# Overlapping the last head's value products with the start of the FFN: new bank rotation, order and waits at the attention/FFN boundary

A Trainium2 kernel in raw Bass, reviewed for correctness before it was run.

## The reference

~~~python
import numpy as np
import jax
import jax.numpy as jnp
def _softmax(x, axis=-1):
    return jax.nn.softmax(x, axis=axis)
def _gelu(x):
    return jax.nn.gelu(x, approximate=True)
def _silu(x):
    return jax.nn.silu(x)
def _sigmoid(x):
    return jax.nn.sigmoid(x)
def _layernorm(x, axis=-1, eps=1e-05):
    m = jnp.mean(x, axis=axis, keepdims=True)
    v = jnp.var(x, axis=axis, keepdims=True)
    return (x - m) / jnp.sqrt(v + eps)
def _scatter_add(tgt, idx, src, axis=0):
    return tgt.at[idx].add(src)
def _segment_sum(src, seg, n):
    return jax.ops.segment_sum(src, seg, n)
kernel_name = 'mk_prb_d1_jaxref_r8_f71899'
def setup_inputs(seed: int=0):
    np.random.seed(seed)
    _w = jnp.asarray
    def _L0_attn_setup():
        import jax, jax.numpy as jnp
        import numpy as np
        DIM = 256
        H = 16
        HKV = 4
        NREP = H // HKV
        ROPE_D = 64
        NOPE_D = 128
        V_D = 128
        QK_D = ROPE_D + NOPE_D
        KV_RANK = 64
        Q_RANK = 192
        B, T = (2, 256)
        def _rope_cache(seq_len, head_dim, dtype=jnp.float32):
            theta = 1.0 / 10000.0 ** (jnp.arange(0, head_dim, 2, dtype=dtype) / head_dim)
            pos = jnp.arange(seq_len, dtype=dtype)
            ang = jnp.outer(pos, theta)
            ang = jnp.concatenate([ang, ang], axis=-1)
            return (jnp.cos(ang), jnp.sin(ang))
        def _rotate_half(x):
            half = x.shape[-1] // 2
            return jnp.concatenate([-x[..., half:], x[..., :half]], axis=-1)
        def _apply_rope(x, cos, sin):
            return x * cos[None, :, None, :] + _rotate_half(x) * sin[None, :, None, :]
        key = jax.random.key(seed)
        ks = jax.random.split(key, 9)
        s = 0.02
        return {'x': jax.random.normal(ks[0], (B, T, DIM), jnp.float32), 'W_kv_down': jax.random.normal(ks[1], (DIM, KV_RANK), jnp.float32) * s, 'W_k_nope': jax.random.normal(ks[2], (KV_RANK, HKV * NOPE_D), jnp.float32) * s, 'W_k_rope': jax.random.normal(ks[3], (KV_RANK, HKV * ROPE_D), jnp.float32) * s, 'W_v': jax.random.normal(ks[4], (KV_RANK, HKV * V_D), jnp.float32) * s, 'W_q_down': jax.random.normal(ks[5], (DIM, Q_RANK), jnp.float32) * s, 'W_q_nope': jax.random.normal(ks[6], (Q_RANK, H * NOPE_D), jnp.float32) * s, 'W_q_rope': jax.random.normal(ks[7], (Q_RANK, H * ROPE_D), jnp.float32) * s, 'W_o': jax.random.normal(ks[8], (H * V_D, DIM), jnp.float32) * s}
    _L0_attn_in = _L0_attn_setup()
    def _L0_ffn_setup():
        import jax, jax.numpy as jnp
        import numpy as np
        QMAX = 127.0
        EPS = 1e-08
        def _quant_per_tensor(x):
            scale = jnp.maximum(jnp.max(jnp.abs(x)) / QMAX, EPS)
            q = jnp.clip(jnp.round(x / scale), -QMAX, QMAX).astype(jnp.int8)
            return (q, scale)
        def _quant_per_channel(w):
            scale = jnp.maximum(jnp.max(jnp.abs(w), axis=1) / QMAX, EPS)
            q = jnp.clip(jnp.round(w / scale[:, None]), -QMAX, QMAX).astype(jnp.int8)
            return (q, scale)
        def _dyn_quant_linear(x, w, b):
            qx, sx = _quant_per_tensor(x)
            qw, sw = _quant_per_channel(w)
            acc = jnp.matmul(qx.astype(jnp.int32), qw.T.astype(jnp.int32))
            return acc.astype(jnp.float32) * (sx * sw) + b
        key = jax.random.key(seed)
        k1, k2, k3, k4, k5 = jax.random.split(key, 5)
        B, S, H, I = (4, 256, 256, 1024)
        hidden_state = jax.random.normal(k1, (B, S, H), dtype=jnp.float32)
        w1 = jax.random.normal(k2, (I, H), dtype=jnp.float32) * (1.0 / np.sqrt(H))
        b1 = jax.random.normal(k3, (I,), dtype=jnp.float32) * 0.02
        w2 = jax.random.normal(k4, (H, I), dtype=jnp.float32) * (1.0 / np.sqrt(I))
        b2 = jax.random.normal(k5, (H,), dtype=jnp.float32) * 0.02
        return {'hidden_state': hidden_state, 'w1': w1, 'b1': b1, 'w2': w2, 'b2': b2}
    _L0_ffn_in = _L0_ffn_setup()
    _d = {'L0_attn_x': _L0_attn_in['x'], 'L0_attn_W_kv_down': _L0_attn_in['W_kv_down'], 'L0_attn_W_k_nope': _L0_attn_in['W_k_nope'], 'L0_attn_W_k_rope': _L0_attn_in['W_k_rope'], 'L0_attn_W_v': _L0_attn_in['W_v'], 'L0_attn_W_q_down': _L0_attn_in['W_q_down'], 'L0_attn_W_q_nope': _L0_attn_in['W_q_nope'], 'L0_attn_W_q_rope': _L0_attn_in['W_q_rope'], 'L0_attn_W_o': _L0_attn_in['W_o'], 'L0_ffn_w1': _L0_ffn_in['w1'], 'L0_ffn_b1': _L0_ffn_in['b1'], 'L0_ffn_w2': _L0_ffn_in['w2'], 'L0_ffn_b2': _L0_ffn_in['b2']}
    _x0 = _d['L0_attn_x']
    _d['L0_attn_x'] = jax.random.normal(jax.random.fold_in(jax.random.key(seed), 1), (2, 1024, 256), dtype=_x0.dtype)
    del _x0
    return _d
def reference(L0_attn_x, L0_attn_W_kv_down, L0_attn_W_k_nope, L0_attn_W_k_rope, L0_attn_W_v, L0_attn_W_q_down, L0_attn_W_q_nope, L0_attn_W_q_rope, L0_attn_W_o, L0_ffn_w1, L0_ffn_b1, L0_ffn_w2, L0_ffn_b2):
    def _L0_attn_ref(x, W_kv_down, W_k_nope, W_k_rope, W_v, W_q_down, W_q_nope, W_q_rope, W_o):
        import jax, jax.numpy as jnp
        import numpy as np
        DIM = 256
        H = 16
        HKV = 4
        NREP = H // HKV
        ROPE_D = 64
        NOPE_D = 128
        V_D = 128
        QK_D = ROPE_D + NOPE_D
        KV_RANK = 64
        Q_RANK = 192
        B, T = (2, 256)
        def _rope_cache(seq_len, head_dim, dtype=jnp.float32):
            theta = 1.0 / 10000.0 ** (jnp.arange(0, head_dim, 2, dtype=dtype) / head_dim)
            pos = jnp.arange(seq_len, dtype=dtype)
            ang = jnp.outer(pos, theta)
            ang = jnp.concatenate([ang, ang], axis=-1)
            return (jnp.cos(ang), jnp.sin(ang))
        def _rotate_half(x):
            half = x.shape[-1] // 2
            return jnp.concatenate([-x[..., half:], x[..., :half]], axis=-1)
        def _apply_rope(x, cos, sin):
            return x * cos[None, :, None, :] + _rotate_half(x) * sin[None, :, None, :]
        Bx, Tx, _ = x.shape
        scale = 1.0 / np.sqrt(QK_D)
        kv_c = x @ W_kv_down
        k_nope = (kv_c @ W_k_nope).reshape(Bx, Tx, HKV, NOPE_D)
        k_rope = (kv_c @ W_k_rope).reshape(Bx, Tx, HKV, ROPE_D)
        v = (kv_c @ W_v).reshape(Bx, Tx, HKV, V_D)
        q_c = x @ W_q_down
        q_nope = (q_c @ W_q_nope).reshape(Bx, Tx, H, NOPE_D)
        q_rope = (q_c @ W_q_rope).reshape(Bx, Tx, H, ROPE_D)
        cos, sin = _rope_cache(Tx, ROPE_D, x.dtype)
        q_rope = _apply_rope(q_rope, cos, sin)
        k_rope = _apply_rope(k_rope, cos, sin)
        q = jnp.concatenate([q_nope, q_rope], axis=-1).transpose(0, 2, 1, 3)
        k = jnp.concatenate([k_nope, k_rope], axis=-1).transpose(0, 2, 1, 3)
        vh = v.transpose(0, 2, 1, 3)
        k = jnp.repeat(k, NREP, axis=1)
        vh = jnp.repeat(vh, NREP, axis=1)
        attn = jnp.einsum('bhqd,bhkd->bhqk', q, k) * scale
        causal = jnp.triu(jnp.ones((Tx, Tx), dtype=bool), k=1)
        attn = jnp.where(causal[None, None], -jnp.inf, attn)
        attn = jax.nn.softmax(attn, axis=-1)
        out = jnp.einsum('bhqk,bhkd->bhqd', attn, vh)
        out = out.transpose(0, 2, 1, 3).reshape(Bx, Tx, H * V_D)
        return out @ W_o
    def _L0_ffn_ref(hidden_state, w1, b1, w2, b2):
        import jax, jax.numpy as jnp
        import numpy as np
        QMAX = 127.0
        EPS = 1e-08
        def _quant_per_tensor(x):
            scale = jnp.maximum(jnp.max(jnp.abs(x)) / QMAX, EPS)
            q = jnp.clip(jnp.round(x / scale), -QMAX, QMAX).astype(jnp.int8)
            return (q, scale)
        def _quant_per_channel(w):
            scale = jnp.maximum(jnp.max(jnp.abs(w), axis=1) / QMAX, EPS)
            q = jnp.clip(jnp.round(w / scale[:, None]), -QMAX, QMAX).astype(jnp.int8)
            return (q, scale)
        def _dyn_quant_linear(x, w, b):
            qx, sx = _quant_per_tensor(x)
            qw, sw = _quant_per_channel(w)
            acc = jnp.matmul(qx.astype(jnp.int32), qw.T.astype(jnp.int32))
            return acc.astype(jnp.float32) * (sx * sw) + b
        h = _dyn_quant_linear(hidden_state, w1, b1)
        h = jax.nn.gelu(h, approximate=False)
        return _dyn_quant_linear(h, w2, b2)
    x = L0_attn_x
    xn = _layernorm(x, axis=-1)
    x = x + _L0_attn_ref(xn, L0_attn_W_kv_down, L0_attn_W_k_nope, L0_attn_W_k_rope, L0_attn_W_v, L0_attn_W_q_down, L0_attn_W_q_nope, L0_attn_W_q_rope, L0_attn_W_o) + _L0_ffn_ref(xn, L0_ffn_w1, L0_ffn_b1, L0_ffn_w2, L0_ffn_b2)
    return x
_drawn_inputs = setup_inputs
def setup_inputs(seed=0):
    import zlib
    import numpy as np
    out = dict(_drawn_inputs(seed))
    spreads = {}
    factors = {'L0_attn_W_kv_down': 8.0,
     'L0_attn_W_k_nope': 8.0,
     'L0_attn_W_k_rope': 8.0,
     'L0_attn_W_v': 8.0,
     'L0_attn_W_q_down': 8.0,
     'L0_attn_W_q_nope': 8.0,
     'L0_attn_W_q_rope': 8.0,
     'L0_attn_W_o': 8.0,
     'L0_ffn_b2': 29.0,
     'L0_ffn_b1': 64.0}
    for name, (base, spread) in spreads.items():
        noise = np.random.default_rng([zlib.crc32(name.encode()), seed]).standard_normal(out[name].shape)
        drawn = base * np.exp(spread * noise) if base else spread * noise
        out[name] = jnp.asarray(drawn.astype(out[name].dtype))
    for name, factor in factors.items():
        out[name] = (out[name] * factor).astype(out[name].dtype)
    return out
~~~

## The kernel before

This version passed the check below.

Parts that the change does not touch are left out, as marked.

~~~python
from contextlib import ExitStack
import concourse.bass as bass
from concourse import mybir
P = 128
B, T, D = 2, 1024, 256
H, HKV = 16, 4
ROPE, NOPE, VD = 64, 128, 128
LAT, QR = 64, 192
INNER = 1024
LN_EPS, Q_EPS, QMAX = 1e-5, 1e-8, 127.0
SCALE = float(ROPE + NOPE) ** -0.5
MAGIC = 12582912.0
MASKED = -1e30
LOWEST = -3e38
N = B * T
NT = T // P
TT = N // P
RES = 4
OUT_AT = {4: 0, 6: 1, 8: 2, 10: 3}
DVE_QUANT = {(0, 1), (1, 1)}
FFN_ORDER = [(1, c) for c in (2, 3, 4, 5, 6, 7, 0, 1)] + [(0, c) for c in range(8)]
FFN_BANKS = (0, 2, 5)
HALVES = (1, 0)
QUARTERS = tuple(2 * h + k for h in HALVES for k in range(2))
REP = H // HKV
STEPS = B * REP
CH = 512
VC = LAT + 1
F32, F32R, F16, BF16, U32 = (mybir.dt.float32, mybir.dt.float32r, mybir.dt.float16, mybir.dt.bfloat16,
                             mybir.dt.uint32)
ALU, ACT, AX = mybir.AluOpType, mybir.ActivationFunctionType, mybir.AxisListType
KEY_BANKS = ((0, 1), (2, 3))
WVO_BANKS = (5, 6, 5, 6)
UNITS = ((7,), (3,), (6,), (5, 1), (2,), (0, 4))
NS = len(UNITS)
WIDE = [P * sum(i + 1 for i in unit) for unit in UNITS]
LAST_OF = [sum(len(unit) for unit in UNITS[:u + 1]) for u in range(NS)]
COLS = {7: 0, 3: 4 * CH, 6: 2 * CH, 5: 0, 1: 6 * P, 2: 4 * CH, 0: 2 * CH, 4: 2 * CH + P}
FIRST_HEAD = 3 * CH + 3 * P
KEYS = {7: (CH, CH), 6: (CH, CH - P), 5: (CH, 2 * P), 4: (CH - P, 2 * P), 3: (CH,), 2: (CH - P,), 1: (2 * P,), 0: (2 * P,)}
VALUES_AT = {0: (0, 1), 1: (2,), 2: (3,), 3: (4,), 4: (5,)}
EXTRA = {0: [(0, "ka", 2), (2, "kb", 2)],
# ... lines 43 to 48 left out
STORED_IN = {n + 1: k for n, extra in EXTRA.items() for _, kind, k in extra if kind == "kb"}
LARGEST_AT = {(2, 1): 0, (2, 2): 1, (2, 3): 2, (2, 4): 3}
ROUND_AT = {(3, 0): 0, (3, 2): 1, (3, 4): 2, (3, 5): 3}
MISC_BASE = 4
LAST = HKV * STEPS
def misc_of(n):
    r, usual = n % REP, []
    if n + 2 < LAST:
        usual += [(2, "query", 0), (5, "query", 1)] if n == 1 else [(1, "query", 0), (4, "query", 1)]
    if n < LAST:
# ... lines 59 to 65 left out
MISC_AT = {(n, kind, k): i for i, (n, kind, k) in enumerate((n, kind, k) for n in range(LAST + 1)
                                                           for _, kind, k in misc_of(n))}
MISC_END = MISC_BASE + len(MISC_AT)
TURNS = [sum(kind == "turn" for m, kind, _ in MISC_AT if m < n) for n in range(LAST + 1)]
def misc_index(n, kind, k):
    return MISC_BASE + MISC_AT[n, kind, k]
ONE_BANK = MISC_BASE + sum(n == 0 for n, _, _ in MISC_AT)
BANK_OF = [7 if i < ONE_BANK or i >= MISC_END else 6 + i % 2 for i in range(MISC_END + 2)]
USERS_AHEAD = [BANK_OF[:i].count(b) for i, b in enumerate(BANK_OF)]
def build(nc, x, w_kv_down, w_k_nope, w_k_rope, w_v, w_q_down, w_q_nope, w_q_rope, w_o, w1, b1, w2, b2,
          cos_rows, sin_rows, out):
    with ExitStack() as ctx:
        def sb(name, shape, dt, where=ctx):
            return where.enter_context(nc.sbuf_tensor(name, shape, dt))
        def sem(name):
            return ctx.enter_context(nc.semaphore(name))
        wq_dram = nc.dram_tensor("wq_split", [H, P, 4 * P], F32).ap()
        kr_dram = nc.dram_tensor("k_rotated", [B, HKV, ROPE, 2, T], F32).ap()
# ... lines 84 to 95 left out
        ident = sb("ident", [P, P], BF16)
        identf = sb("identf", [P, P], F32)
        ones_b = sb("ones_b", [P, 2 * P + 8], BF16)
        onesf = sb("onesf", [P, P], F32)
        ffn_t = sb("ffn_t", [P, 2 * H * D], BF16)
        qx_t = ffn_t[:, 0:2 * N].rearrange("p (k n) -> p k n", k=2)
        w1_t = ffn_t[:, 2 * N:2 * N + 2 * INNER].rearrange("p (k n) -> p k n", k=2)
        w2_t = ffn_t[:, 2 * N + 2 * INNER:2 * N + 4 * INNER].rearrange("p (t n) -> p t n", n=D)
        wo_sb = ffn_t[:, :].bitcast(F32).rearrange("p (h n) -> p h n", n=D)
        small = sb("small", [P, 256], F32)
        sm = {}
        at = 0
        for name, w in (("mean_var", 2 * TT), ("var_eps", TT), ("rstd", TT), ("half", 4), ("rsx", 1), ("rw1s", 8), ("rw2s", 2), ("rkpow", 1), ("rsh", 1), ("tick", 1), ("xall", 1), ("sx", 1), ("w1s", 8),
                        ("w2s", 2), ("s1", 8), ("b1", 8), ("kmax", 2), ("kpow", 1), ("hmax", 16), ("hrow", 1),
                        ("hall", 1), ("sh", 1), ("mcol", 2 * NT), ("recip", 8), ("xrow", 1), ("gelu", 1), ("xmax", 4)):
            sm[name] = small[:, at:at + w]
            at += w
        assert at <= 256
        bnst = sb("bnst", [P, 4, 6], F32)
        psum = ctx.enter_context(nc.psum_tensor("psum", [P, 8 * CH], F32))
        bank = [psum[:, i * CH:(i + 1) * CH] for i in range(8)]
        rest_of_head, first_of_head = bank[5][:, 0:7 * VC], psum[:, FIRST_HEAD:FIRST_HEAD + VC]
        def misc_bank(idx):
            return bank[BANK_OF[idx]]
        keys_mem = ExitStack()
        ctx.enter_context(keys_mem)
        with ExitStack() as upper_rows_of_keys:
            q_swap = sb("q_swap", [ROPE, T], F32, upper_rows_of_keys)
        wkr_hi = sb("wkr_hi", [P, 2, HKV * ROPE], F32R, keys_mem)
        wkr_lo = sb("wkr_lo", [P, 2, HKV * ROPE], F32R, keys_mem)
        kt_a = [sb("kt_a0", [P, CH], F32, keys_mem)]
        kt_b = sb("kt_b", [P, CH], F32, keys_mem)
        k_split = [sb("k_split0", [P, 2, CH], F32R, keys_mem)]
        prep = ExitStack()
        ctx.enter_context(prep)
        wk_sb = sb("wk_sb", [LAT, HKV * NOPE], F32, prep)
        wv_sb = sb("wv_sb", [LAT, HKV * VD], F32, prep)
        wd = sb("wd", [P, 2, QR + LAT], F32, prep)
# ... lines 134 to 190 left out
        S = {n: sem(n) for n in names}
# ... lines 192 to 204 left out
        NPART = 4
        PT = TT // NPART
# ... lines 207 to 212 left out
        def _(sp):
# ... lines 214 to 274 left out
            def turn_unit(n, u):
                if n:
                    sp.wait_ge(S["pv_done"], NS * (n - 1) + u + 1)
                elif u == 5:
                    sp.wait_ge(S["kvt_psum"], 1)
                for h, done in enumerate(("hi_done", "lo_done")):
                    sp.wait_ge(S[done], NS * n + u + 1)
                    half = slice(h * WIDE[u] // P, (h + 1) * WIDE[u] // P)
                    sp.dma_start(pt[u][:, half, :], p_src[u][:, h, :], transpose=True).then_inc(p_in[u], 16)
            for g in range(HKV):
                for s in range(STEPS):
# ... lines 286 to 307 left out
                    if s % REP == REP - 1:
                        b = s // REP
                        sp.wait_ge(kr_stored[0], 16 * (2 * b + 1 if g == 0 else 2 * b + 5))
                        sp.wait_ge(S["score_done"], NS * (n + 1))
                        for k, dst in enumerate((k_hi[b], k_lo[b])):
                            sp.dma_start(dst[0:ROPE, :].bitcast(F32), kr_dram[b, g + 1, :, k, :]).then_inc(kr_in[b], 16)
# ... lines 314 to 317 left out
            sp.sem_inc(S["att_sp"], 1)
            sp.wait_ge(S["pv_done"], NS * LAST)
            for k in range(2):
                sp.dma_start(b2_row[:, k, :], b2.rearrange("(a n) -> a n", a=1).broadcast_to([P, D])).then_inc(S["b2_in"], 16)
# ... lines 322 to 328 left out
        def _(pool):
            pool.memset(identf[:, :], 0.0).then_inc(S["consts"], 1)
            pool.memset(ident[:, :], 0.0).then_inc(S["consts"], 1)
            pool.memset(cmask[:, :], 0.0).then_inc(S["consts"], 1)
# ... lines 333 to 365 left out
            HR = ROPE // 2
# ... lines 367 to 380 left out
            def split_query(n):
                if n >= 2:
                    pool.wait_ge(S["score_done"], NS * (n - 1))
                pool.tensor_copy(q_hi[n % 2][:, :], q_raw[n % 2][:, :]).then_inc(S["qhi_done"], 1)
                pool.wait_ge(S["qhi_done"], n + 1)
# ... lines 386 to 396 left out
            def weight_integers(k, w, q, tiles, name):
# ... lines 398 to 402 left out
                pool.wait_ge(S["w_rounded"], k + 1)
                pool.tensor_scalar(q, w, -MAGIC, None, ALU.add).then_inc(S[name], 1)
                pool.wait_ge(S[name], 1)
            for n in range(LAST):
# ... lines 407 to 412 left out
                if n == 1:
                    weight_integers(0, w1_sb, w1q, INNER // P, "w1q_done")
                    weight_integers(1, w2_sb, w2q, D // P, "w2q_done")
            pool.wait_ge(S["qlo_done"], LAST)
            pool.sem_inc(S["att_pool"], 1)
            pool.wait_ge(S["b2_in"], 32)
# ... lines 419 to 430 left out
        def _(act):
# ... lines 432 to 531 left out
            def latents_high(k, src):
                act.activation(kv_tok[:, 8 * k:8 * k + 8, 0:LAT], src.rearrange("p (t l) -> p t l", l=LAT), ACT.Copy)\
                   .then_inc(S["kvt_hi"], 1)
            def turn_high(pair, k, idx):
                act.wait_ge(S["misc_full"], idx + 1)
                act.activation(o_hi[pair][:, k * CH:(k + 1) * CH], misc_bank(idx), ACT.Copy).then_inc(S["o_hi_done"], 1)
            def exponentials(n, u):
# ... lines 539 to 553 left out
                ins.then_inc(S["exp_done"], 1)
            for n in range(LAST + 1):
                s = n % STEPS
                for j in range(NS):
                    if n < LAST:
                        exponentials(n, j)
                    if n == 0 and j < 4:
                        wvo_high(j)
                    if n == 0 and j == 4:
                        act.wait_ge(S["kvt_psum"], 1)
                        latents_high(0, bank[5])
                    for slot, kind, k in misc_of(n):
# ... lines 566 to 569 left out
                            query(n + 2, s + 2, idx, k)
                        elif kind in ("w", "x"):
                            turned_integers(kind, k, idx)
                        elif kind == "turn":
                            turn_high(1 if s % REP == 1 else 0, k, idx)
                        elif kind == "kb":
                            keys_high(k)
                        elif kind == "kv":
                            act.wait_ge(S["misc_full"], idx + 1)
                            latents_high(1, misc_bank(idx))
            act.activation(sm["gelu"], sm["half"][:, 0:1], ACT.Gelu)
            act.wait_ge(S["b1_in"], 16)
            for i in range(16):
                half, c = FFN_ORDER[i]
                act.wait_ge(S["f_psum"], i + 1)
                if i == 6:
                    for s in ("att_pool", "att_sp"):
                        act.wait_ge(S[s], 1)
                first = FFN_BANKS[i % 3] * CH
                act.activation(hid[:, half, c, :], psum[:, first:first + 2 * CH], ACT.Gelu,
                               scale=sm["s1"][:, c:c + 1], bias=sm["b1"][:, c:c + 1]).then_inc(S["f_gelu"], 1)
                if i < 2:
                    turn_high(1, i, MISC_END + i)
            for t in range(4):
                for hf in range(2):
                    if (t, hf) in DVE_QUANT:
                        continue
                    act.wait_ge(S["f_round"], 2 * t + hf + 1)
                    if t >= 2 and hf == 0:
                        act.wait_ge(S["f_out"], 2 * (t - 1))
                    cs = slice(4 * hf, 4 * hf + 4)
                    act.activation(hqs[t % 2][:, cs, :], hid_quarter(t)[:, cs, :], ACT.Copy, bias=-MAGIC)\
                       .then_inc(S["f_quant"], 1)
        @block.vector
        def _(dve):
            step = [0]
            def chained(ins):
                step[0] += 1
# ... lines 608 to 610 left out
            def statistics(t):
# ... lines 612 to 617 left out
                chained(ins)
                dve.tensor_scalar(sm["var_eps"][:, PT * t:PT * t + PT], mv[:, PT * t:PT * t + PT, 1], LN_EPS, None,
                                  ALU.add).then_inc(S["var_done"], 1)
            def layernorm(t):
                dve.wait_ge(S["rstd_done"], t + 1)
                for i in range(PT):
                    k = PT * t + i
                    ins = dve.tensor_scalar(acc[:, k, :], acc[:, k, :], mv[:, k, 0:1], sm["rstd"][:, k:k + 1],
                                            ALU.subtract, ALU.mult)
                ins.then_inc(S["xn_done"], 1)
            def swapped_key_weights():
# ... lines 629 to 664 left out
            def largest(t):
                dve.wait_ge(S["xn_done"], t + 1)
                dve.tensor_reduce(sm["xmax"][:, t:t + 1], acc[:, PT * t:PT * t + PT, :].rearrange("p t d -> p (t d)"),
                                  AX.X, ALU.max, apply_absolute_value=True).then_inc(S["xpart_done"], 1)
            def keys_products(n):
                cb = slice(n % 2 * CH, (n % 2 + 1) * CH)
                dve.wait_ge(S["kr_psum"], n + 1)
                if n >= 2:
                    dve.wait_ge(S["kr_lo"], n - 1)
                dve.tensor_tensor(kt_a[n % 2][:, :], bank[KEY_BANKS[n % 2][0]], cos_sb[:, cb], ALU.mult).then_inc(S["kr_ab"], 1)
                if n >= 1:
                    dve.wait_ge(S["kr_sum"], n)
                dve.tensor_tensor(kt_b[:, :], bank[KEY_BANKS[n % 2][1]], sin_sb[:, cb], ALU.mult).then_inc(S["kr_ab"], 1)
            layernorm(1)
            xt_low(0)
# ... lines 680 to 697 left out
            def latent_powers():
                chained(dve.tensor_reduce(sm["kmax"][LAT:P, 0:1], kv_f[LAT:P, :], AX.X, ALU.max, apply_absolute_value=True))
                chained(dve.tensor_scalar(sm["kmax"][LAT:P, 1:2], sm["kmax"][LAT:P, 0:1], 1e-30, None, ALU.max))
                chained(dve.tensor_single_scalar(sm["kpow"][LAT:P, :].bitcast(U32), sm["kmax"][LAT:P, 1:2].bitcast(U32),
                                                 0x7F800000, ALU.bitwise_and))
                chained(dve.tensor_copy(sm["kpow"][0:LAT, :], sm["kpow"][LAT:P, :]))
                chained(dve.reciprocal(sm["rkpow"][LAT:P, :], sm["kpow"][LAT:P, :]))
                dve.sem_inc(S["kv_scaled"], 1)
            def maxima(n, u):
                dve.wait_ge(S["score_done"], NS * n + u + 1)
                for i in UNITS[u]:
                    dve.tensor_reduce(sm["mcol"][:, NT * (n % 2) + i:NT * (n % 2) + i + 1],
                                      psum[:, COLS[i]:COLS[i] + (i + 1) * P], AX.X, ALU.max, negate=True)\
                       .then_inc(S["max_done"], 1)
            def low(n, u):
                o = COLS[UNITS[u][0]]
                dve.wait_ge(S["exp_done"], NS * n + u + 1)
                dve.tensor_tensor(p_src[u][:, 1, :], psum[:, o:o + WIDE[u]], p_src[u][:, 0, :], ALU.subtract)\
                   .then_inc(S["lo_done"], 1)
            def normalise(m, first):
                part = first_of_head if first else rest_of_head
                hb = part.rearrange("p (t c) -> p t c", c=VC)
                tiles, odd = (slice(0, 1) if first else slice(1, NT)), m % 2
                rc = sm["recip"][:, tiles]
                if first:
                    dve.wait_ge(S["pv_done"], NS * (m + 1))
                else:
                    dve.wait_ge(S["rest_done"], m + 1)
                dve.reciprocal(rc, hb[:, :, LAT]).then_inc(S["norm_step"], 1)
                dve.wait_ge(S["norm_step"], 2 * m + (2 if first else 1))
                if not first and odd == 0 and m >= 2:
                    dve.wait_ge(S["misc_full"], misc_index(m + 1, "turn", 0) + 1)
                dve.tensor_tensor(o_norm[:, tiles, LAT * odd:LAT * odd + LAT], hb[:, :, 0:LAT],
                                  rc.unsqueeze(2).broadcast_to([P, 1 if first else NT - 1, LAT]), ALU.mult)\
                   .then_inc(S["head_read"], 1)
            def turn_low(pair, k, nth, idx):
                dve.wait_ge(S["o_hi_done"], nth)
                c = slice(k * CH, (k + 1) * CH)
# ... lines 736 to 746 left out
            def latents_low(k, src):
                dve.wait_ge(S["kvt_hi"], k + 1)
                return dve.tensor_tensor(kv_tok[:, 8 * k:8 * k + 8, VC:VC + LAT], src.rearrange("p (t l) -> p t l", l=LAT),
                                         kv_tok[:, 8 * k:8 * k + 8, 0:LAT], ALU.subtract)
            def weight_largest(k):
                dve.wait_ge(S["w2_in" if k else "w1_in"], 16)
                name = "w1s" if k == 0 else "w2s"
                chained(dve.tensor_reduce(sm[name], w1_sb if k == 0 else w2_sb, AX.X, ALU.max, apply_absolute_value=True))
                chained(dve.tensor_scalar(sm[name], sm[name], 1.0 / QMAX, Q_EPS, ALU.mult, ALU.max))
                chained(dve.reciprocal(sm["r" + name], sm[name]))
                dve.sem_inc(S["w_scaled"], 1)
            def wvo_low(k):
                dve.wait_ge(S["wvo_hi_done"], k + 1)
                dve.scalar_tensor_tensor(out=wvo_lo[:, 2 * k:2 * k + 2, :],
                                         in0=bank[WVO_BANKS[k]].rearrange("p (h n) -> p h n", n=D),
                                         scalar=sm["kpow"], in1=wvo_hi[:, 2 * k:2 * k + 2, :],
                                         op0=ALU.mult, op1=ALU.subtract).then_inc(S["wvo_lo_done"], 1)
            def activation_scale(idx):
                dve.wait_ge(S["misc_full"], idx + 1)
                dve.tensor_reduce(sm["xall"], misc_bank(idx)[:, 0:P], AX.X, ALU.max).then_inc(misc_used(idx), 1)
                dve.wait_ge(misc_used(idx), USERS_AHEAD[idx] + 1)
                chained(dve.tensor_scalar(sm["sx"], sm["xall"], 1.0 / QMAX, Q_EPS, ALU.mult, ALU.max))
                dve.tensor_scalar(sm["s1"], sm["w1s"], sm["sx"], None, ALU.mult)
                chained(dve.reciprocal(sm["rsx"], sm["sx"]))
            def rotated_half(kind, n, idx):
                cb = slice(n % 2 * CH, (n % 2 + 1) * CH)
                dve.wait_ge(S["misc_full"], idx + 1)
                if kind == "ka":
                    dve.wait_ge(S["kr_lo"], n)
                    dve.tensor_tensor(kt_a[0][:, :], misc_bank(idx), cos_sb[:, cb], ALU.mult).then_inc(misc_used(idx), 1)
                else:
                    dve.wait_ge(S["kr_sum"], n)
                    dve.tensor_tensor(kt_b[:, :], misc_bank(idx), sin_sb[:, cb], ALU.mult).then_inc(misc_used(idx), 1)
                    dve.wait_ge(misc_used(idx), USERS_AHEAD[idx] + 1)
                    dve.tensor_tensor(kt_a[0][:, :], kt_a[0][:, :], kt_b[:, :], ALU.add).then_inc(S["kr_sum"], 1)
            def round_part(t):
                part = acc[:, PT * t:PT * (t + 1), :].rearrange("p t d -> p (t d)")
                dve.wait_ge(S["xt_psum"], 2 * NPART)
                dve.tensor_scalar(part, part, sm["rsx"], MAGIC, ALU.mult, ALU.add).then_inc(S["x_rounded"], 1)
            for n in range(LAST + 1):
                s, r = n % STEPS, n % REP
                for j in range(NS):
                    if n and j == NS - 1:
                        normalise(n - 1, False)
                    if n < LAST:
                        maxima(n, j)
                    if j and n < LAST:
                        low(n, j - 1)
                    elif n and j == 0:
                        low(n - 1, NS - 1)
                    if n >= 2 and j == 0:
                        normalise(n - 2, True)
                    if n == 0 and 0 < j < 5:
                        wvo_low(j - 1)
                    if n == 0 and j == 5:
                        latents_low(0, bank[5]).then_inc(S["kvt_lo"], 1)
                    if (n, j) in ((1, 1), (1, 4)):
                        weight_largest(j // 4)
# ... lines 805 to 809 left out
                    for slot, kind, k in misc_of(n):
                        if slot != j:
                            continue
                        if kind in ("ka", "kb"):
                            rotated_half(kind, k, misc_index(n, kind, k))
                        if kind == "xmax":
                            activation_scale(misc_index(n, kind, k))
                        if kind == "turn":
                            turn_low(1 if r == 1 else 0, k, TURNS[n] + 2 - k, misc_index(n, kind, k))
                        if kind == "out":
                            add_out(1 - s // REP, k, misc_index(n, kind, k))
                    if (n, j) in LARGEST_AT:
                        largest(LARGEST_AT[n, j])
                    if (n, j) in ROUND_AT:
                        round_part(ROUND_AT[n, j])
                    if (n, j) == max(LARGEST_AT):
                        dve.wait_ge(S["xpart_done"], NPART)
                        dve.tensor_reduce(sm["xrow"], sm["xmax"], AX.X, ALU.max).then_inc(S["xmax_done"], 1)
            normalise(LAST - 1, True)
            for k in range(2):
                dve.tensor_scalar(dg[:, k, :], identf[:, :], sm["w2s"][:, k:k + 1], None, ALU.mult).then_inc(S["f_dg"], 1)
            for i in range(16):
                dve.wait_ge(S["f_gelu"], i + 1)
                ins = dve.tensor_reduce(sm["hmax"][:, i:i + 1], hid[:, FFN_ORDER[i][0], FFN_ORDER[i][1], :], AX.X, ALU.max,
                                        apply_absolute_value=True)
                if i < 2:
                    turn_low(1, i, TURNS[LAST] + i + 1, MISC_END + i)
                if i in OUT_AT:
                    k = OUT_AT[i]
                    dve.wait_ge(S["f_att"], k + 1)
                    a = acc[:, NT + 2 * k:NT + 2 * k + 2, :]
                    dve.tensor_tensor(a, bank[(4, 7)[k % 2]].rearrange("p (t n) -> p t n", n=D), a, ALU.add)\
                       .then_inc(S["f_step"], 1)
            ins.then_inc(S["f_max"], 1)
            dve.wait_ge(S["f_max"], 1)
            dve.tensor_reduce(sm["hrow"], sm["hmax"], AX.X, ALU.max).then_inc(S["f_hrow"], 1)
            dve.wait_ge(S["f_hrow_spread"], 1)
            dve.tensor_reduce(sm["hall"], bank[6][:, 0:P], AX.X, ALU.max).then_inc(S["f_hall"], 1)
            dve.wait_ge(S["f_hall"], 1)
            dve.tensor_scalar(sm["sh"], sm["hall"], 1.0 / QMAX, Q_EPS, ALU.mult, ALU.max).then_inc(S["f_step"], 1)
            dve.wait_ge(S["f_step"], 5)
            dve.reciprocal(sm["rsh"], sm["sh"]).then_inc(S["f_step"], 1)
            dve.wait_ge(S["f_step"], 6)
            def result(u):
# ... lines 854 to 856 left out
                dve.tensor_tensor(res[u % RES][:, :, :], bank[u % 4].rearrange("p (t n) -> p t n", n=D), s2_row[:, :, :],
                                  ALU.mult).then_inc(S["f_mul"], 1)
            for t in range(4):
                for hf in range(2):
                    h = hid_quarter(t)[:, 4 * hf:4 * hf + 4, :]
                    dve.tensor_scalar(h, h, sm["rsh"], MAGIC, ALU.mult, ALU.add).then_inc(S["f_round"], 1)
                    if (t, hf) in DVE_QUANT:
                        dve.wait_ge(S["f_round"], 2 * t + hf + 1)
                        dve.tensor_scalar(hqs[t % 2][:, 4 * hf:4 * hf + 4, :], h, -MAGIC, None, ALU.add)\
                           .then_inc(S["f_quant_dve"], 1)
                if t == 0:
                    dve.wait_ge(S["f_dgps"], 1)
                    for k in range(2):
                        dve.tensor_scalar(s2_row[:, k, :], bank[7][:, 0:D], sm["sh"], None, ALU.mult).then_inc(S["f_s2"], 1)
                    dve.wait_ge(S["f_s2"], 2)
                if t == 2:
# ... lines 873 to 877 left out
        def _(pe):
            def mm(dst, lhs, rhs, start, stop, last=None):
                ins = pe.matmul(dst, lhs, rhs, start=start, stop=stop, skip_group_check=True)
                if last is not None:
# ... lines 882 to 998 left out
            def scores(n, u):
                b = (n % STEPS) // REP
                qh, ql = q_hi[n % 2], q_lo[n % 2]
                if NS * n + u >= 3:
                    pe.wait_ge(S["lo_done"], NS * n + u - 2)
                if u == 2 and n >= 2:
                    pe.wait_ge(S["head_read"], 2 * (n - 1))
                for i in UNITS[u]:
                    qs, k0 = slice(i * P, (i + 1) * P), 0
                    for w in KEYS[i]:
                        ks = slice(k0, k0 + w)
                        o = psum[:, COLS[i] + k0:COLS[i] + k0 + w]
                        diagonal = k0 <= i * P < k0 + w
                        if diagonal:
                            mm(o[:, i * P - k0:(i + 1) * P - k0], ident[:, :], cmask[:, :], True, False)
                        mm(o, qh[:, qs], k_hi[b][:, ks], not diagonal, False)
                        mm(o, qh[:, qs], k_lo[b][:, ks], False, False)
                        ins = mm(o, ql[:, qs], k_hi[b][:, ks], False, True)
                        k0 += w
                ins.then_inc(S["score_done"], 1)
            def values_of(m, u, tile, at):
                o = first_of_head if tile == 0 else rest_of_head[:, (tile - 1) * VC:tile * VC]
                for j in range(tile + 1):
                    hi, lo = (pt[u][:, h * WIDE[u] // P + at + j, :] for h in range(2))
                    v = kv_tok[:, NT * ((m % STEPS) // REP) + j, :]
                    mm(o, hi, v[:, 0:VC], j == 0, False)
                    mm(o[:, 0:LAT], hi, v[:, VC:VC + LAT], False, False)
                    ins = mm(o, lo, v[:, 0:VC], False, j == tile)
                return ins
            def values(m, u):
                if m:
                    pe.wait_ge(S["head_read"], 2 * m - 1)
                pe.wait_ge(p_in[u], 32 * (m + 1))
                at = 0
                for tile in UNITS[u]:
                    if tile:
                        ins = values_of(m, u, tile, at)
                    at += tile + 1
                ins.then_inc(S["rest_done" if 0 in UNITS[u] else "pv_done"], 1)
            def first_values(m):
                pe.wait_ge(S["lo_done"], min(NS * (m + 1) + 3, NS * LAST))
                if m:
                    pe.wait_ge(S["head_read"], 2 * m)
                values_of(m, NS - 1, 0, 0).then_inc(S["pv_done"], 1)
            def turn_pair(k, idx, read):
                pe.wait_ge(S["head_read"], read)
                misc_free(idx)
                for i in range(4):
                    ins = pe.transpose(misc_bank(idx)[:, i * P:(i + 1) * P], o_norm[:, 4 * k + i, :], identf[:, :])
                ins.then_inc(S["misc_full"], 1)
            def out_product(o, k, entry):
# ... lines 1050 to 1062 left out
            def turn_latents(dst, k):
                for i in range(8):
                    t = 8 * k + i
                    ins = pe.transpose(dst[:, i * LAT:(i + 1) * LAT], kv_f[LAT:P, t * P:(t + 1) * P], identf[LAT:P, LAT:P])
                return ins
            def join_outputs(k):
                if k == 0:
# ... lines 1070 to 1074 left out
                for i in range(4):
                    h = 4 * k + i
                    row = LAT * (h % 2)
                    ins = mm(bank[WVO_BANKS[k]][row:row + LAT, (i // 2) * D:(i // 2 + 1) * D], wkv_t[:, HKV + h // REP, :],
                             wo_sb[:, h, :], True, True)
                ins.then_inc(S["wvo_psum"], 1)
            def turn_integers(kind, k, idx):
                misc_free(idx)
                if kind == "x":
                    pe.wait_ge(S["x_rounded"], k // 2 + 1)
                    for i in range(PT):
                        ins = pe.transpose(misc_bank(idx)[:, i * P:(i + 1) * P],
                                           acc[:, PT * (k // 2) + i, (k % 2) * P:(k % 2 + 1) * P], identf[:, :])
                else:
                    pe.wait_ge(S["w1q_done" if k < 2 else "w2q_done"], 1)
                    for i in range(8):
                        tile = (w1q[:, i, k * P:(k + 1) * P] if k < 2
                                else w2q[:, i % 2, 4 * (k - 2) + i // 2::INNER // P])
                        ins = pe.transpose(misc_bank(idx).bitcast(BF16)[:, i * P:(i + 1) * P], tile, ident[:, :])
                ins.then_inc(S["misc_full"], 1)
            pe.wait_ge(S["down_lo"], 3 * NPART)
            pe.wait_ge(S["down_hi"], 4 * NPART)
            pe.wait_ge(S["kr_ab"], 4)
            for n in range(LAST + 1):
                g, s = n // STEPS, n % STEPS
                if n < LAST:
                    pe.wait_ge(S["qlo_done"], n + 1)
                    if s % REP == 0:
                        pe.wait_ge(kr_in[s // REP], 32 * (g + 1))
                for j in range(NS):
                    if n and j == NS - 1:
                        first_values(n - 1)
                    if n < LAST:
                        scores(n, j)
                    if n == 0 and j < 4:
                        join_outputs(j)
                    if n == 0 and j == 4:
                        pe.wait_ge(S["wvo_lo_done"], 3)
                        pe.wait_ge(S["kv_pow"], 1)
                        turn_latents(bank[5], 0).then_inc(S["kvt_psum"], 1)
                    if n == 1 and j == 0:
                        pe.wait_ge(S["ones_set"], 3)
                        pe.wait_ge(S["wvo_lo_done"], 4)
                        pe.wait_ge(S["kvt_lo"], 1)
                    if n:
                        for u in VALUES_AT.get(j, ()):
                            values(n - 1, u)
                    for slot, kind, k in misc_of(n):
                        if slot != j:
# ... lines 1124 to 1132 left out
                            misc_free(idx)
                            turn_latents(misc_bank(idx), 1).then_inc(S["misc_full"], 1)
                        elif kind in ("w", "x"):
                            turn_integers(kind, k, idx)
                        elif kind in ("ka", "kb"):
                            loop_keys(kind, k, idx)
                        elif kind == "xmax":
                            misc_free(idx)
                            pe.wait_ge(S["xmax_done"], 1)
                            spread_rows(misc_bank(idx), sm["xrow"]).then_inc(S["misc_full"], 1)
                        elif kind == "turn":
                            turn_pair(k, idx, 2 * (n - 1) - k)
                        else:
                            out_tiles(k, 2 * g + 2 * (s // REP) - 2, idx, misc_index(n - n % REP + 1, "turn", k // 2))
            end = LAST
            pe.wait_ge(S["lo_done"], NS * LAST)
            for i in range(16):
                half, c = FFN_ORDER[i]
                if i >= 3:
                    pe.wait_ge(S["f_gelu"], i - 2)
                if i == 2:
                    pe.wait_ge(S["misc6_used"], BANK_OF.count(6))
                for h in range(2):
                    for k in range(2):
                        mm(bank[FFN_BANKS[i % 3] + h], w1_t[:, k, c * P:(c + 1) * P],
                           qx_t[:, k, half * T + h * CH:half * T + (h + 1) * CH], k == 0, k == 1,
                           S["f_psum"] if h and k else None)
                if i < 2:
                    turn_pair(i, MISC_END + i, 2 * end)
                if i in OUT_AT:
                    k = OUT_AT[i]
                    if k == 0:
                        pe.wait_ge(S["misc7_used"], BANK_OF.count(7))
                    if k >= 2:
                        pe.wait_ge(S["f_step"], k - 1)
                    out_product(bank[(4, 7)[k % 2]], k, 2 * HKV - 2).then_inc(S["f_att"], 1)
            pe.wait_ge(S["f_dg"], 2)
            pe.wait_ge(S["f_step"], 4)
            for k in range(2):
                ins = mm(bank[7][:, k * P:(k + 1) * P], onesf[:, :], dg[:, k, :], True, True)
            ins.then_inc(S["f_dgps"], 1)
            pe.wait_ge(S["f_gelu"], 16)
            pe.wait_ge(S["f_hrow"], 1)
            spread_rows(bank[6], sm["hrow"]).then_inc(S["f_hrow_spread"], 1)
            for u in range(TT // 2):
# ... lines 1178 to 1183 left out
                for i in range(2):
                    tok = slice(((2 * u + i) % 4) * P, ((2 * u + i) % 4 + 1) * P)
                    for c in range(8):
                        mm(bank[u % 4][:, i * D:(i + 1) * D], hqs[t % 2][:, c, tok], w2_t[:, c, :], c == 0, c == 7,
                           S["f_out"] if (i == 1 and c == 7) else None)
_INS = ["L0_attn_x", "L0_attn_W_kv_down", "L0_attn_W_k_nope", "L0_attn_W_k_rope", "L0_attn_W_v", "L0_attn_W_q_down",
        "L0_attn_W_q_nope", "L0_attn_W_q_rope", "L0_attn_W_o", "L0_ffn_w1", "L0_ffn_b1", "L0_ffn_w2", "L0_ffn_b2"]
# ... lines 1191 to 1198 left out
def kernel(**inputs):
# ... lines 1200 to 1204 left out
    for name in _INS:
        a = np.ascontiguousarray(inputs[name])
        arrays[f"in_{name}"] = a
        args.append(nc.dram_tensor(f"in_{name}", a.shape, mybir.dt.from_np(a.dtype), kind="ExternalInput").ap())
    for name, a in zip(("cos", "sin"), rotation_tables()):
        arrays[f"in_{name}"] = a
        args.append(nc.dram_tensor(f"in_{name}", a.shape, F32, kind="ExternalInput").ap())
    out = nc.dram_tensor("out_x", (B, T, D), F32, kind="ExternalOutput").ap()
# ... lines 1213 to 1216 left out
~~~

## The change

The change lets the tensor engine start the FFN's first layer before the last attention head is finished. `values(LAST - 1, u)` for units 2 to 5 and `first_values(LAST - 1)` are slotted behind FFN products 0, 2, 4 and 6, so the PE has work while the transposed probabilities arrive. The last head's first tile moves to bank 4. The FFN rotates over banks 0/1, 2/3 and 6/7 until bank 5 is free. Normalising, turning and output products of the last heads move to later FFN steps.

~~~diff
--- before.py
+++ after.py
@@ -15,12 +15,15 @@
 N = B * T
 NT = T // P
 TT = N // P
 RES = 4
-OUT_AT = {4: 0, 6: 1, 8: 2, 10: 3}
+OUT_AT = {11: 0, 12: 1, 13: 2, 14: 3}
+TURN_AT = {8: 0, 9: 1}
+VALUES_BEHIND = {0: 2, 2: 3, 4: 4, 6: 5}
+HEADS_AT = 6
 DVE_QUANT = {(0, 1), (1, 1)}
-FFN_ORDER = [(1, c) for c in (2, 3, 4, 5, 6, 7, 0, 1)] + [(0, c) for c in range(8)]
-FFN_BANKS = (0, 2, 5)
+FFN_ORDER = [(h, c) for h in range(2) for c in range(8)]
+FFN_BANKS = (0, 2, 6, 0, 2, 6, 0, 2, 0, 2, 5, 0, 2, 5, 0, 2)
 HALVES = (1, 0)
 QUARTERS = tuple(2 * h + k for h in HALVES for k in range(2))
 REP = H // HKV
 STEPS = B * REP
@@ -114,8 +117,10 @@
         bnst = sb("bnst", [P, 4, 6], F32)
         psum = ctx.enter_context(nc.psum_tensor("psum", [P, 8 * CH], F32))
         bank = [psum[:, i * CH:(i + 1) * CH] for i in range(8)]
         rest_of_head, first_of_head = bank[5][:, 0:7 * VC], psum[:, FIRST_HEAD:FIRST_HEAD + VC]
+        def first_head(m):
+            return first_of_head if m + 1 < LAST else bank[4][:, 0:VC]
         def misc_bank(idx):
             return bank[BANK_OF[idx]]
         keys_mem = ExitStack()
         ctx.enter_context(keys_mem)
@@ -581,16 +586,16 @@
             act.wait_ge(S["b1_in"], 16)
             for i in range(16):
                 half, c = FFN_ORDER[i]
                 act.wait_ge(S["f_psum"], i + 1)
-                if i == 6:
+                if i == 0:
                     for s in ("att_pool", "att_sp"):
                         act.wait_ge(S[s], 1)
-                first = FFN_BANKS[i % 3] * CH
+                first = FFN_BANKS[i] * CH
                 act.activation(hid[:, half, c, :], psum[:, first:first + 2 * CH], ACT.Gelu,
                                scale=sm["s1"][:, c:c + 1], bias=sm["b1"][:, c:c + 1]).then_inc(S["f_gelu"], 1)
-                if i < 2:
-                    turn_high(1, i, MISC_END + i)
+                if i in TURN_AT:
+                    turn_high(1, TURN_AT[i], MISC_END + TURN_AT[i])
             for t in range(4):
                 for hf in range(2):
                     if (t, hf) in DVE_QUANT:
                         continue
@@ -714,9 +719,9 @@
                 dve.wait_ge(S["exp_done"], NS * n + u + 1)
                 dve.tensor_tensor(p_src[u][:, 1, :], psum[:, o:o + WIDE[u]], p_src[u][:, 0, :], ALU.subtract)\
                    .then_inc(S["lo_done"], 1)
             def normalise(m, first):
-                part = first_of_head if first else rest_of_head
+                part = first_head(m) if first else rest_of_head
                 hb = part.rearrange("p (t c) -> p t c", c=VC)
                 tiles, odd = (slice(0, 1) if first else slice(1, NT)), m % 2
                 rc = sm["recip"][:, tiles]
                 if first:
@@ -785,9 +790,9 @@
                 dve.tensor_scalar(part, part, sm["rsx"], MAGIC, ALU.mult, ALU.add).then_inc(S["x_rounded"], 1)
             for n in range(LAST + 1):
                 s, r = n % STEPS, n % REP
                 for j in range(NS):
-                    if n and j == NS - 1:
+                    if 0 < n < LAST and j == NS - 1:
                         normalise(n - 1, False)
                     if n < LAST:
                         maxima(n, j)
                     if j and n < LAST:
@@ -824,17 +829,20 @@
                         round_part(ROUND_AT[n, j])
                     if (n, j) == max(LARGEST_AT):
                         dve.wait_ge(S["xpart_done"], NPART)
                         dve.tensor_reduce(sm["xrow"], sm["xmax"], AX.X, ALU.max).then_inc(S["xmax_done"], 1)
-            normalise(LAST - 1, True)
-            for k in range(2):
-                dve.tensor_scalar(dg[:, k, :], identf[:, :], sm["w2s"][:, k:k + 1], None, ALU.mult).then_inc(S["f_dg"], 1)
             for i in range(16):
                 dve.wait_ge(S["f_gelu"], i + 1)
                 ins = dve.tensor_reduce(sm["hmax"][:, i:i + 1], hid[:, FFN_ORDER[i][0], FFN_ORDER[i][1], :], AX.X, ALU.max,
                                         apply_absolute_value=True)
-                if i < 2:
-                    turn_low(1, i, TURNS[LAST] + i + 1, MISC_END + i)
+                if i == HEADS_AT:
+                    normalise(LAST - 1, False)
+                    normalise(LAST - 1, True)
+                    for k in range(2):
+                        dve.tensor_scalar(dg[:, k, :], identf[:, :], sm["w2s"][:, k:k + 1], None, ALU.mult)\
+                           .then_inc(S["f_dg"], 1)
+                if i in TURN_AT:
+                    turn_low(1, TURN_AT[i], TURNS[LAST] + TURN_AT[i] + 1, MISC_END + TURN_AT[i])
                 if i in OUT_AT:
                     k = OUT_AT[i]
                     dve.wait_ge(S["f_att"], k + 1)
                     a = acc[:, NT + 2 * k:NT + 2 * k + 2, :]
@@ -1016,9 +1024,9 @@
                         ins = mm(o, ql[:, qs], k_hi[b][:, ks], False, True)
                         k0 += w
                 ins.then_inc(S["score_done"], 1)
             def values_of(m, u, tile, at):
-                o = first_of_head if tile == 0 else rest_of_head[:, (tile - 1) * VC:tile * VC]
+                o = first_head(m) if tile == 0 else rest_of_head[:, (tile - 1) * VC:tile * VC]
                 for j in range(tile + 1):
                     hi, lo = (pt[u][:, h * WIDE[u] // P + at + j, :] for h in range(2))
                     v = kv_tok[:, NT * ((m % STEPS) // REP) + j, :]
                     mm(o, hi, v[:, 0:VC], j == 0, False)
@@ -1094,9 +1102,9 @@
                 ins.then_inc(S["misc_full"], 1)
             pe.wait_ge(S["down_lo"], 3 * NPART)
             pe.wait_ge(S["down_hi"], 4 * NPART)
             pe.wait_ge(S["kr_ab"], 4)
-            for n in range(LAST + 1):
+            for n in range(LAST):
                 g, s = n // STEPS, n % STEPS
                 if n < LAST:
                     pe.wait_ge(S["qlo_done"], n + 1)
                     if s % REP == 0:
@@ -1144,22 +1152,34 @@
                             turn_pair(k, idx, 2 * (n - 1) - k)
                         else:
                             out_tiles(k, 2 * g + 2 * (s // REP) - 2, idx, misc_index(n - n % REP + 1, "turn", k // 2))
             end = LAST
-            pe.wait_ge(S["lo_done"], NS * LAST)
+            for u in range(2):
+                values(LAST - 1, u)
             for i in range(16):
                 half, c = FFN_ORDER[i]
-                if i >= 3:
-                    pe.wait_ge(S["f_gelu"], i - 2)
-                if i == 2:
-                    pe.wait_ge(S["misc6_used"], BANK_OF.count(6))
+                taken = [k for k in range(i) if abs(FFN_BANKS[k] - FFN_BANKS[i]) < 2]
+                if i < 2:
+                    pe.wait_ge(S["lo_done"], NS * LAST - (2 if i == 0 else 0))
+                if taken:
+                    pe.wait_ge(S["f_gelu"], taken[-1] + 1)
+                if i == FFN_BANKS.index(6):
+                    for b in (6, 7):
+                        pe.wait_ge(S[f"misc{b}_used"], BANK_OF[:MISC_END].count(b))
+                if i == FFN_BANKS.index(5):
+                    pe.wait_ge(S["head_read"], 2 * LAST)
                 for h in range(2):
                     for k in range(2):
-                        mm(bank[FFN_BANKS[i % 3] + h], w1_t[:, k, c * P:(c + 1) * P],
+                        mm(bank[FFN_BANKS[i] + h], w1_t[:, k, c * P:(c + 1) * P],
                            qx_t[:, k, half * T + h * CH:half * T + (h + 1) * CH], k == 0, k == 1,
                            S["f_psum"] if h and k else None)
-                if i < 2:
-                    turn_pair(i, MISC_END + i, 2 * end)
+                if i in VALUES_BEHIND:
+                    values(LAST - 1, VALUES_BEHIND[i])
+                    if i == HEADS_AT:
+                        first_values(LAST - 1)
+                if i in TURN_AT:
+                    pe.wait_ge(S["f_gelu"], 6)
+                    turn_pair(TURN_AT[i], MISC_END + TURN_AT[i], 2 * end)
                 if i in OUT_AT:
                     k = OUT_AT[i]
                     if k == 0:
                         pe.wait_ge(S["misc7_used"], BANK_OF.count(7))
~~~

## The check

The check is the build for the chip, then a run in the instruction-level simulator with its race detector on. The run must end, and the outputs must be finite and agree with the reference within bounds. The ways it can end:

A. it passes
B. a data race: two accesses to the same memory (SBUF, PSUM or DRAM) that nothing orders, a PSUM bank conflict among them
C. a semaphore race: a wait that different increments can meet, or an increment or clear that is not ordered with a wait and can change what the wait sees
D. deadlock or hang: instructions wait on each other for ever, whether the build finds the cycle, the simulator stops, or the run times out
E. NaN or inf turns up in an output or on the way
F. wrong values: finite, but they differ from the reference by more than the check allows
G. a read of memory that was never written or still holds another tile's data, or an access out of bounds
H. the build refuses the kernel: no space, an operand or instruction that the hardware rules do not allow, or a check of the builder such as low-precision accumulation
I. the chip stops the program with an error

## The review, before the run

Constants: `LAST` = 32 and `NS` = 6. `FIRST_HEAD` = 3·512 + 3·128 = 1920, so `first_of_head` is columns 1920..1984, inside bank 3 (1536..2047).

**Banks 2/3 at FFN step 1 (least trusted).** `first_head(m)` moves only head 31 to bank 4. Head 30 has `m + 1 = 31 < LAST`, so its first tile stays in bank 3.
- Writer: `first_values(30)` on the PE at n = 31, j = 5.
- Reader: DVE `normalise(n - 2, True)` at n = 32, j = 0. It follows `low(n - 1, NS - 1)`, the instruction that brings `lo_done` to 192. It reads bank 3 twice, in `dve.reciprocal(rc, hb[:, :, LAT])` and in the multiply that brings `head_read` to 62.
- Next writer: FFN step 1 with `FFN_BANKS[1]` = 2. Its h = 1 matmuls fill all of bank 3.

PE waits before that write:
- `values(31, 0..2)` wait for `head_read` ≥ 2·31 − 1 = 61, which is `normalise(30, False)`.
- `taken` is empty for i = 1, because |0 − 2| is not below 2.
- The remaining wait is `lo_done` ≥ 192, posted before `normalise(30, True)` starts.
- `p_in[2]` comes through SP, whose visible waits in `turn_unit` are on `pv_done`, `hi_done` and `lo_done`. None is on `head_read`.

The first wait for `head_read` ≥ 62 is in `first_values(31)`, behind step 6. Nothing visible orders the DVE reads of columns 1920..1984 against the PE write. The old code was covered: `first_values(31)` waited for 62 before any FFN product, and `turn_pair(0, …, 2 * end)` behind step 0 waited for 64 before step 1. Both moved later. Even if DVE usually finishes first, the accesses are unordered. The Trainium skill's PSUM page also makes a PE write against a DVE read of one bank and quadrant a collision.

**Banks 0/1 at step 0.** `lo_done` ≥ 190 covers `low(31, 3)`, the last reader of units 0 and 3. Safe.

**Bank 4.** `first_values(31)` waits for `lo_done` 192, past `low(31, 4)`. `out_product` into bank 4 at i = 11 follows the PE's earlier wait for `head_read` 64. Safe.

**Bank 5.** `rest_of_head` is read by `normalise(31, False)`. Step 10 waits for `head_read` ≥ 64. Safe.

**Banks 6/7.** Step 2 waits for all users ahead of `MISC_END` in both banks, the count the two tail turns build on. Step 5 waits for `f_gelu` 3. The turns in bank 7 wait for `f_gelu` 6, which is step 5's read. Step 10 also takes `f_gelu` 6. Safe.

**Reuse by `taken`.** Steps 3, 4, 6, 7, 8, 9, 11 and 13 wait for `f_gelu` 1, 2, 4, 5, 7, 8, 9 and 11. Each is the last user of an overlapping pair. Safe.

**Deadlock.** DVE at i = 6 waits for `rest_done` 32 and `pv_done` 192, both issued by the PE behind step 6 without needing later DVE work. ACT `turn_high` at i = 8 needs the PE turn, which needs `head_read` 64 from DVE at i = 6. `f_step` still gets 4 + 1 + 1. `norm_step` is 63 and 64 for head 31, as awaited. No cycle found.

**PE loop shortened to `range(LAST)`.** Turns fall at odd n, and `TURNS[LAST]` is used as the full count, so no misc work should exist at n = 32. Part of `misc_of` is not shown, a small hang risk.

**`hid` overlay.** Half 0 now comes first and waits for `att_pool` and `att_sp` at i = 0. Half 1 starts at i = 8, after all value products have retired through `f_psum`. That fits half 1 lying over memory the products read, but the layout is not shown.

**Numerics and shapes.** `hmax` covers the same sixteen blocks in another order, and the maximum does not change. The bank 4 slice has the same 65 columns. Nothing new.

Chances: A 6%, B 86%, C 1%, D 3%, E 0.5%, F 2%, G 1%, H 0.3%, I 0.2%.

Forecast: B

## The result

The version failed with a data race.

~~~text
PsumBankConflict: PSUM bank conflict (core 0): PE WRITE(psum) and the earlier DVE READ(psum) both use PSUM bank 3, partitions 0-31, and nothing orders them: the earlier instruction is DVE instruction #769 and engine PE is only synchronized with DVE instructions through #768. Two engines may not access one 2048-byte PSUM bank within the same 32-partition quadrant at the same time, reads included and whether or not their bytes overlap (here partitions 0-127 on DVE and 0-127 on PE): the bank is one single-ported RAM per partition and the hardware does not arbitrate. On trn2 the NEFF runs to completion and NRT reports TRAINIUM_NC_ERROR_TYPE_PSUM_COLLISION (NRT_EXEC_COMPLETED_WITH_ERR, code 1004), a colliding read can return corrupted data and a colliding Activation or DVE write is mostly dropped; measured for every pairing of a PE write, an Activation read or write and a DVE read or write in one block, clean across quadrants and across banks. Order the two with a semaphore wait, or put them on different banks. (neuron-cc's scheduler fences such pairs, in a pass concourse does not run; Tile serializes the accesses to each PSUM bank.)
Prior Instruction I-4551 : DVE Reciprocal wait:S[pv_done]>=186 out=[dt.float32@small_set+148:[[256, 128], [1, 1]]] in=[dt.float32@psum_set+1984:[[4096, 128], [65, 1]]]  update:S[norm_step]++1
Current Instruction I-11584 :  PE Matmult out=[dt.float32@psum_set+1536:[[4096, 128], [1, 512]]] in=[dt.bfloat16@ffn_t_set+512:[[8192, 128], [1, 512]], dt.bfloat16@ffn_t_set+4224:[[8192, 128], [1, 128]]] start_tensor_calc=True stop_tensor_calc=False tile_size=(128, 128) tile_position=(0, 0) 
~~~

## The repair

A later version passed the same check. Against the failing version:

~~~diff
--- before.py
+++ after.py
@@ -1154,18 +1154,20 @@
                             out_tiles(k, 2 * g + 2 * (s // REP) - 2, idx, misc_index(n - n % REP + 1, "turn", k // 2))
             end = LAST
             for u in range(2):
                 values(LAST - 1, u)
             for i in range(16):
                 half, c = FFN_ORDER[i]
                 taken = [k for k in range(i) if abs(FFN_BANKS[k] - FFN_BANKS[i]) < 2]
                 if i < 2:
                     pe.wait_ge(S["lo_done"], NS * LAST - (2 if i == 0 else 0))
+                if i == 1:
+                    pe.wait_ge(S["head_read"], 2 * (LAST - 1))
                 if taken:
                     pe.wait_ge(S["f_gelu"], taken[-1] + 1)
                 if i == FFN_BANKS.index(6):
                     for b in (6, 7):
                         pe.wait_ge(S[f"misc{b}_used"], BANK_OF[:MISC_END].count(b))
                 if i == FFN_BANKS.index(5):
                     pe.wait_ge(S["head_read"], 2 * LAST)
                 for h in range(2):
                     for k in range(2):
~~~

## Why

The fault is a missing wait on the PE before FFN step 1 writes PSUM bank 3.

`FIRST_HEAD` is 3·512 + 3·128 = 1920, so `first_of_head` is columns 1920 to 1984, inside bank 3 (1536 to 2047). The change moves only the last head away: `return first_of_head if m + 1 < LAST else bank[4][:, 0:VC]`. Head 30 still leaves its first tile in bank 3.

The tool's two instructions can be counted out.
- The DVE Reciprocal waits for `pv_done` ≥ 186 = 6·31, which is `normalise(30, True)`. It reads column 1984 = 1920 + `LAT`.
- The PE Matmult writes 512 columns from 1536, with `start_tensor_calc=True`. Its operands are `ffn_t` + 512 (`k` = 0, half 0, `h` = 1) and + 4224 = 4096 + 128 (`c` = 1). `FFN_ORDER[1]` is (0, 1), so this is step 1, writing bank `FFN_BANKS[1]` + 1 = 3.

On DVE, at `n` = 32 and `j` = 0, `low(n - 1, NS - 1)` brings `lo_done` to 192, and `normalise(n - 2, True)` follows it. Before step 1 the PE waits for `lo_done` ≥ `NS * LAST` = 192, which is satisfied just before the Reciprocal. That fits "only synchronized with DVE instructions through #768", with the Reciprocal as #769. Reading #768 as that `low` is an inference from code order.

The other PE waits also fall short. `head_read` becomes 2m + 1 after `normalise(m, False)` and 2m + 2 after `normalise(m, True)`. `values(31, u)` asks for 2·31 − 1 = 61, one short of the 62 that marks head 30's first tile as read. `taken` is empty at `i` = 1. The first wait for 62 sits in `first_values(31)`, now behind step 6.

Earlier use of the bank was guarded. `scores` has `if u == 2 and n >= 2:` with `pe.wait_ge(S["head_read"], 2 * (n - 1))`, because unit 2 (columns 1024 to 1919) reaches into bank 3. There are no scores for `n` = 32. In the version before, `first_values(31)` waited for 62 ahead of every FFN product, and `turn_pair` behind step 0 waited for 64 ahead of step 1. The change moved both later, and with them the order they had supplied.

The repair is two lines: `if i == 1:` and `pe.wait_ge(S["head_read"], 2 * (LAST - 1))`, which is 62. The increment is on the multiply of `normalise(30, True)`, and that multiply waits on `norm_step` for the Reciprocal. So 62 covers both of its reads of bank 3. It is the wait of `scores` taken at `n` = `LAST`.

This is a cure and not a silencing: it orders the write after the last read. It adds no cycle: on DVE `normalise(30, True)` comes right after the `low` that the PE already waits for, and beyond that it needs `pv_done` 186, which the PE issues at `n` = 31, before step 1. The repaired version passed. Its diff holds nothing else, so the remaining lines of the change (bank 4 for the last head, the new rotation, the later turns and outputs) stayed as they were.

The evidence does not settle whether the two accesses met in time in the simulator, nor how far the outputs would have been off. Keeping head 30's first tile out of banks 2 and 3 as well would need another bank and its own check of order; not run.

## On a chip

Yes, it could do harm: by the Trainium skill's PSUM page, a PE write and a VectorE read of one bank and quadrant at the same time raise a collision error (the run completes with status 1004), and the colliding read returns wrong data. By the code, a step 1 write that lands before the DVE reads would also replace head 30's first tile with an FFN product. Whether the two would overlap in a given chip run is not run.

## The review in hindsight

The review named the letter and the exact pair: `normalise(30, True)` reading columns 1920 to 1984 against the `h` = 1 matmuls of step 1.

The deciding step was to ask which heads still use bank 3 after the move. It took `first_head(m)` at `m` = 30 and found "`m + 1 = 31 < LAST`, so its first tile stays in bank 3." It then went through the PE waits ahead of step 1, among them 61 for `head_read` and 192 for `lo_done`, and placed the `lo_done` increment before the reads in DVE order.

It also found what the old code had relied on: `first_values(31)` and `turn_pair`, whose waits had stood ahead of step 1 and were moved behind it. The repair adds the value it named as missing, 62.

No real flaw bears on the result. The reuse list leaves out steps 12, 14 and 15, which by the `taken` rule wait for `f_gelu` 10, 12 and 13.

## What to carry to other kernels

When work is moved later, list the waits that move with it and ask which later writes were ordered only by them; a wait inside a moved helper may have guarded a bank that the helper does not touch. When one trip's buffer is relocated, check the trip before it, whose reader may still be in the old place. Count the semaphore to the exact increment that follows the last read: here 61 and 62 were different reads. For PSUM compare whole banks per quadrant, since a PE write and a DVE read conflict there whatever their columns.
